# A change to a kernel

A Trainium2 kernel in raw Bass. Each change is traced through the code before it is run; then its result is given, and at the end why.

## The inputs

From the reference program:

~~~python
kernel_name = 'mk_seq_postln_d1_jaxref_r8_54e6e2'
_drawn_inputs = setup_inputs
def setup_inputs(seed: int=0):
    np.random.seed(seed)
    _w = jnp.asarray
    def _L0_attn_setup():
        import jax, jax.numpy as jnp
        import numpy as np
        DT_MIN, DT_MAX = (0.001, 0.1)
        CHUNK = 64
        key = jax.random.key(seed)
        ks = jax.random.split(key, 8)
        b, L, D = (2, 512, 128)
        d_inner, d_state, nheads, K = (256, 128, 32, 4)
        conv_dim = d_inner + 2 * d_state
        d_in_proj = 2 * d_inner + 2 * d_state + nheads
        f32 = jnp.float32
        return {'x': jax.random.normal(ks[0], (b, L, D), f32), 'in_proj_w': jax.random.normal(ks[1], (d_in_proj, D), f32) * D ** (-0.5), 'conv_w': jax.random.normal(ks[2], (conv_dim, K), f32) * 0.3, 'conv_b': jnp.zeros((conv_dim,), f32), 'dt_bias': jax.random.normal(ks[3], (nheads,), f32) * 0.5, 'A_log': jnp.log(jax.random.uniform(ks[4], (nheads,), f32, 1.0, 16.0)), 'D_skip': jnp.ones((nheads,), f32), 'norm_w': jnp.ones((d_inner,), f32), 'out_proj_w': jax.random.normal(ks[5], (D, d_inner), f32) * d_inner ** (-0.5), 'ln_w': jnp.ones((D,), f32), 'ln_b': jnp.zeros((D,), f32)}
    _L0_attn_in = _L0_attn_setup()
    def _L0_ffn_setup():
        import jax, jax.numpy as jnp
        import numpy as np
        B, S, H, I, E, K = (4, 256, 128, 344, 4, 2)
        key = jax.random.key(seed)
        ks = jax.random.split(key, 8)
        inv_h = 1.0 / np.sqrt(H)
        inv_i = 1.0 / np.sqrt(I)
        return {'x': jax.random.normal(ks[0], (B, S, H), jnp.float32), 'gate_w': jax.random.normal(ks[1], (E, H), jnp.float32) * inv_h, 'eg': jax.random.normal(ks[2], (E, I, H), jnp.float32) * inv_h, 'eu': jax.random.normal(ks[3], (E, I, H), jnp.float32) * inv_h, 'ed': jax.random.normal(ks[4], (E, H, I), jnp.float32) * inv_i, 'sg': jax.random.normal(ks[5], (I, H), jnp.float32) * inv_h, 'su': jax.random.normal(ks[6], (I, H), jnp.float32) * inv_h, 'sd': jax.random.normal(ks[7], (H, I), jnp.float32) * inv_i}
    _L0_ffn_in = _L0_ffn_setup()
    _d = {'L0_attn_x': _L0_attn_in['x'], 'L0_attn_in_proj_w': _L0_attn_in['in_proj_w'], 'L0_attn_conv_w': _L0_attn_in['conv_w'], 'L0_attn_conv_b': _L0_attn_in['conv_b'], 'L0_attn_dt_bias': _L0_attn_in['dt_bias'], 'L0_attn_A_log': _L0_attn_in['A_log'], 'L0_attn_D_skip': _L0_attn_in['D_skip'], 'L0_attn_norm_w': _L0_attn_in['norm_w'], 'L0_attn_out_proj_w': _L0_attn_in['out_proj_w'], 'L0_attn_ln_w': _L0_attn_in['ln_w'], 'L0_attn_ln_b': _L0_attn_in['ln_b'], 'L0_ffn_gate_w': _L0_ffn_in['gate_w'], 'L0_ffn_eg': _L0_ffn_in['eg'], 'L0_ffn_eu': _L0_ffn_in['eu'], 'L0_ffn_ed': _L0_ffn_in['ed'], 'L0_ffn_sg': _L0_ffn_in['sg'], 'L0_ffn_su': _L0_ffn_in['su'], 'L0_ffn_sd': _L0_ffn_in['sd']}
    _x0 = _d['L0_attn_x']
    _d['L0_attn_x'] = jax.random.normal(jax.random.fold_in(jax.random.key(seed), 1), (8, 256, 128), dtype=_x0.dtype)
    del _x0
    return _d
def setup_inputs(seed=0):
    import zlib
    import numpy as np
    out = dict(_drawn_inputs(seed))
    spreads = {'L0_attn_conv_b': (0.0, 0.1),
     'L0_attn_D_skip': (1.0, 0.2),
     'L0_attn_norm_w': (1.0, 0.2),
     'L0_attn_ln_w': (1.0, 0.2),
     'L0_attn_ln_b': (0.0, 0.1)}
    factors = {}
    for name, (base, spread) in spreads.items():
        noise = np.random.default_rng([zlib.crc32(name.encode()), seed]).standard_normal(out[name].shape)
        drawn = base * np.exp(spread * noise) if base else spread * noise
        out[name] = jnp.asarray(drawn.astype(out[name].dtype))
    for name, factor in factors.items():
        out[name] = (out[name] * factor).astype(out[name].dtype)
    return out
~~~

## The kernel

This version passes the check below. Parts that the changes do not touch are left out, as marked.

~~~python
from contextlib import ExitStack
import numpy as np
import concourse.bass as bass
from concourse import mybir
F32 = mybir.dt.float32
F32R = mybir.dt.float32r
ALU = mybir.AluOpType
ACT = mybir.ActivationFunctionType
P = 128
NB, L, D = 8, 256, 128
NT = L // P
Q = 64
NC = L // Q
NH, HD = 32, 8
DI = NH * HD
NP = NH // 2
K = 4
DT_MIN, DT_MAX = 0.001, 0.1
EPS = 1e-5
E, I = 4, 344
NE = E + 1
HC = [(0, 128), (128, 128), (256, 88)]
BT = 512
NBLK = NB * L // BT
NR = 64 + 4 * NC
PADW = 96 * NH // 4
class Batch:
    def __init__(self, k, par, half):
        self.k, self.par, self.half = k, par, half
        self.first = isinstance(k, int) and k == 0
        self.early = isinstance(k, int) and k < 2
def mamba_moe(nc, a, out):
    with ExitStack() as ctx:
        def sb(name, shape, dt=F32):
            return ctx.enter_context(nc.sbuf_tensor(name, shape, dt))
        def sem(name):
            return ctx.enter_context(nc.semaphore(name))
        def view(t, part, nparts, off, dims):
            row = 1
            for n in t.shape[1:]:
                row *= n
            return bass.AP(t, part * row + off, [[row, nparts], *dims])
        sums_d = [nc.dram_tensor(f"sums_d{p}", [64, NC, Q], F32, kind="Internal").ap() for p in range(2)]
        bank = [ctx.enter_context(nc.psum_tensor(f"bank{i}", [P, 512], F32)) for i in range(8)]
# ... lines 45 to 50 left out
        ident = sb("ident", [P, P])
        tril = sb("tril", [P, Q])
        negpar = sb("negpar", [64, 2])
        reset = sb("reset", [64, L])
        selE = sb("selE", [64, DI], F32R)
        ones4_f = sb("ones4_f", [NR, NC, P])
        hilo = sb("hilo", [2, 2])
        ones = sb("ones", [P, 2])
        ones32 = sb("ones32", [32, P])
        cw_b = sb("cw_b", [P, K, 512])
        w_cv = sb("w_cv", [P, 320])
        w_hi = sb("w_hi", [P, 320], F32R)
        w_lo = sb("w_lo", [P, 320], F32R)
        cv_hi = sb("cv_hi", [P, K, 512], F32R)
        cv_lo = sb("cv_lo", [P, K, 512], F32R)
        cb_r = sb("cb_r", [2, 512], F32R)
        ones_r = sb("ones_r", [2, L], F32R)
        dtb = sb("dtb", [64, 1])
        dtb_h = sb("dtb_h", [64, 1])
        alog = sb("alog", [64, 1])
        aexp = sb("aexp", [64, 1])
        aneg = sb("aneg", [64, 1])
        dskip = sb("dskip", [P, 2])
        nw = sb("nw", [P, 2])
        wo = sb("wo", [P, 2, D])
        lnw = sb("lnw", [P, D])
        lnb = sb("lnb", [P, D])
# ... lines 78 to 97 left out
        neg = [sb(f"neg{p}", [NR, NC, 2, Q], F32R) for p in range(2)]
        mov = [sb(f"mov{p}", [NR, NP * Q], F32R) for p in range(2)]
# ... lines 100 to 108 left out
        xpad = sb("xpad", [P, NC, PADW])
# ... lines 110 to 113 left out
        sel_f, selE_f = ee[0:64, :, :].rearrange("p a n -> p (a n)"), mm[0:64, 0, 0:DI]
        st = sb("st", [P, 3, DI])
        stm = sb("stm", [P, DI])
        yo = sb("yo", [P, 2, L])
        yv = sb("yv", [P, 2, L])
        yf = sb("yf", [P, 2, L])
        ysq = sb("ysq", [P, 2, L])
        cb_f, cb_h, cb_s = (t[0:2, :, :].rearrange("r m l -> r (m l)") for t in (yo, yv, ysq))
        xx = sb("xx", [P, 2, NT, D])
        bn = sb("bn", [P, NT, 6])
        mv = sb("mv", [P, NT, 2])
# ... lines 125 to 137 left out
        x1 = sb("x1", [P, NB * NT, D])
        x1_flat = x1[:, :, :].rearrange("p t d -> p (t d)")
        w_raw, gu_f = x1_flat[:, 0:832], x1_flat[:, 0:NE * I]
        wo_f = x1_flat[:, NE * I:NE * I + 2 * D].rearrange("p (g d) -> p g d", g=2)
        x1h = sb("x1h", [D, NB * L], F32R)
        x1l = sb("x1l", [D, NB * L], F32R)
        lg = sb("lg", [P, NB * NT, E])
        s_w = sem("weights_loaded")
        s_w2 = sem("ffn_weights_loaded")
        s_gu = sem("gate_loaded")
        s_up = sem("up_loaded")
        s_xin = [sem(f"x_loaded{p}") for p in range(2)]
        s_su = sem("setup_vector")
        s_sua = sem("setup_scalar")
        s_sup = sem("setup_pool")
        s_ps = sem("pool_setup_step")
        s_xh = sem("x_high")
        s_xl = sem("x_low")
        s_dtp = sem("dt_in_psum")
        s_xp = sem("xbc_z_in_psum")
# ... lines 158 to 207 left out
        s_lp = sem("logits_in_psum")
        s_lg = sem("logits_kept")
        s_gp = sem("gate_in_psum")
        s_uo = sem("up_in_psum")
# ... lines 212 to 227 left out
        NTT = NB * NT
# ... lines 229 to 236 left out
        cts = sb("cts", [P, NTT])
        comb = sb("comb", [P, NTT, E])
        block = ctx.enter_context(nc.Block())
        N_W = 19
        N_PS = 13
        @block.sync
        def _(sp):
            def load_x(b):
                at, once = (x if isinstance(x, int) else sp.snap(x) for x in (b.k * (D * L), b.k - 1))
                if not b.early:
                    sp.wait_ge(s_xh, once)
                    sp.wait_ge(s_xl, once)
                    sp.wait_ge(s_x2x, once)
                sp.dma_start(xTf[:, b.par, :], bass.AP(a["xT"].tensor, at, [[L, D], [1, L]])).then_inc(s_xin[b.par], 16)
                sp.dma_start(xtok[:, b.par, :, :], bass.AP(a["x"].tensor, at, [[D, P], [P * D, NT], [1, D]])).then_inc(s_xin[b.par], 16)
            def flatten(b):
                made, sent = (x if isinstance(x, int) else sp.snap(x) for x in (b.k + 1, 16 * (b.k + 1)))
                sp.wait_ge(s_ah, made)
                sp.wait_ge(s_al, made)
                if not b.early:
                    sp.wait_ge(s_g, b.k)
                if b.early and not b.first:
                    sp.wait_ge(s_ps, N_PS)
                if b.first:
                    sp.wait_ge(s_ps, N_PS)
                sp.dma_start(sums_d[b.par].rearrange("h c q -> h (c q)"), a_hl[:, :].bitcast(F32)).then_inc(s_fw, 16)
                sp.wait_ge(s_fw, sent)
                for part in range(2):
                    for h2 in range(2):
                        row = 64 + NC * (2 * part + h2)
                        dst = mov[b.par][row:row + NC, :].bitcast(F32).rearrange("c (h q) -> c h q", q=Q)
                        src = sums_d[b.par][32 * part:32 * part + 32].rearrange("(h g) c q -> g c h q", g=2)[h2]
                        sp.dma_start(dst, src).then_inc(s_fl[b.par], 16)
            sp.dma_start(w_raw[:, 0:800], a["in_wT"]).then_inc(s_w, 16)
            sp.dma_start(w_raw[:, 800:832], a["in_wT"][:, 768:800]).then_inc(s_w, 16)
            load_x(Batch(0, 0, 0))
            sp.dma_start(cw_b[:, :, :], a["cwT"].rearrange("(o k) c -> o k c", o=1).broadcast_to([P, K, 512])).then_inc(s_w, 16)
            for r in range(2):
                sp.dma_start(yo[r:r + 1, :, :].rearrange("r m l -> r (m l)"), a["cb"]).then_inc(s_w, 16)
                sp.dma_start(dtb[32 * r:32 * r + 32, :], a["dtb"]).then_inc(s_w, 16)
                sp.dma_start(alog[32 * r:32 * r + 32, :], a["alog"]).then_inc(s_w, 16)
            for dst, name in ((ident, "c_ident"), (tril, "c_tril"), (negpar, "c_negpar"), (reset, "c_reset"),
                              (selE_f, "c_selE"), (sel_f, "c_sel"), (hilo, "c_hilo"), (nw, "nw"), (dskip, "dskip")):
                sp.dma_start(dst[:, :], a[name]).then_inc(s_w, 16)
            sp.dma_start(ones4_f[64:NR, :, :], a["c_ones4"]).then_inc(s_w, 16)
            load_x(Batch(1, 1, 0))
            sp.dma_start(wo_f[:, :, :], a["woT"].rearrange("(g p) d -> p g d", p=P)).then_inc(s_w2, 16)
            sp.dma_start(lnw[:, :], a["lnw"].broadcast_to([P, D])).then_inc(s_w2, 16)
            sp.dma_start(lnb[:, :], a["lnb"].broadcast_to([P, D])).then_inc(s_w2, 16)
            sp.dma_start(gw[:, :], a["gwT"]).then_inc(s_w2, 16)
            flatten(Batch(0, 0, 0))
            sp.wait_ge(s_su, 4)
            sp.dma_start(gu_f[:, 0:E * I], a["egT"]).then_inc(s_gu, 16)
            sp.dma_start(gu_f[:, E * I:], a["sgT"]).then_inc(s_gu, 16)
            for c, (h0, hn) in enumerate(HC):
                sp.dma_start(wd[0:hn, 0:E, c, :], a["edT"][:, h0:h0 + hn, :].rearrange("e i d -> i e d")).then_inc(s_w2, 16)
                sp.dma_start(wd[0:hn, E, c, :], a["sdT"][h0:h0 + hn, :]).then_inc(s_out if c == len(HC) - 1 else s_w2, 16)
            sp.wait_ge(s_sua, 4)
            sp.wait_ge(s_sup, 1)
            sp.dma_start(gu_f[:, 0:E * I], a["euT"]).then_inc(s_up, 16)
            sp.dma_start(gu_f[:, E * I:], a["suT"]).then_inc(s_up, 16)
            flatten(Batch(1, 1, 0))
            def body(b, nxt, nxt2, prv):
                if nxt2:
                    load_x(nxt2)
                if nxt and not nxt.early:
                    flatten(nxt)
# ... lines 304 to 313 left out
        def schedule(pieces, eng):
            def body(b, nxt, prv):
                pieces(b, nxt, prv)
            b = [Batch(k, k % 2, k // 2) for k in range(NB)]
            body(None, b[0], None)
            body(b[0], b[1], None)
            with eng.Fori(0, NB // 2 - 1) as i:
                k0, k1, k2, k3 = (Batch(2 * i + n, n % 2, i + n // 2) for n in range(4))
                body(k1, k2, k0)
                body(k2, k3, k1)
            body(b[7], None, b[6])
            body(None, None, b[7])
        @block.tensor
        def _(pe):
            def mm3(dst, hi, lo, rhi, rlo, first, last):
                pe.matmul(dst, hi, rhi, start=first, stop=False)
                pe.matmul(dst, hi, rlo, start=False, stop=False)
                return pe.matmul(dst, lo, rhi, start=False, stop=last)
# ... lines 332 to 342 left out
            def conv(b, dst, chunks):
                for m, ch in enumerate(chunks):
                    o = dst[:, m * L:(m + 1) * L]
                    for t in range(K):
                        c = slice(ch * P, ch * P + P)
                        mm3(o, cv_hi[:, t, c], cv_lo[:, t, c], xTh[b.par][:, t:t + L], xTl[b.par][:, t:t + L], t == 0, False)
                    ins = pe.matmul(o, cb_r[:, ch * P:ch * P + P], ones_r[:, :], start=False, stop=True)
                ins.then_inc(s_xp, 1)
            def x_proj(b):
                if b.first:
                    pe.wait_ge(s_su, 5)
                    pe.wait_ge(s_sua, 3)
                    pe.wait_ge(s_ps, N_PS)
                else:
                    pe.wait_ge(s_pad, 4 * b.k - 2)
                    pe.wait_ge(s_xd, 2 * b.k - 1)
                conv(b, ps_b, (0, 1))
            def bc_proj(b):
                pe.wait_ge(s_td, b.k + 1)
                conv(b, ps_a, (2, 3))
            def z_proj(b):
                pe.wait_ge(s_sl, 3 * b.k + 1)
                h, l = xTh[b.par][:, K - 1:], xTl[b.par][:, K - 1:]
                for m in range(2):
                    c = slice(m * P, m * P + P)
                    ins = mm3(ps_b[:, m * L:(m + 1) * L], w_hi[:, c], w_lo[:, c], h, l, True, True)
                ins.then_inc(s_xp, 1)
            def turn_dt(b):
                pe.wait_ge(s_sl, 3 * b.k + 2)
                pe.wait_ge(s_d2, b.k + 1)
                pe.wait_ge(s_dg, b.k + 1)
                pe.matmul(ps_a[:, 0:64], dd2[:, 0, :, :].rearrange("h a q -> h (a q)"), ident[0:64, 0:64], start=True, stop=True)
                for c in range(1, NC):
                    pe.transpose(ps_a[:, c * 64:c * 64 + 64], dd2[:, c, :, :].rearrange("h a q -> h (a q)"), ident[0:64, 0:64])
                pe.matmul(ps_a[:, 256:320], ones32[:, :], ddiag[:, :, :], start=True, stop=True).then_inc(s_ddp, 1)
            def turn_b(b):
                pe.wait_ge(s_sl, 3 * b.k + 3)
                pe.matmul(ps_b[0:Q, 0:P], bc[b.par][:, 0, 0:Q], ident[:, :], start=True, stop=True)
                for c in range(1, 3):
                    ins = pe.transpose(ps_b[0:Q, c * P:c * P + P], bc[b.par][:, 0, c * Q:c * Q + Q], ident[:, :])
                ins.then_inc(s_btp, 1)
            def spread_exp(b):
                pe.wait_ge(s_ddt, b.k + 1)
                pe.wait_ge(s_eh, b.k + 1)
                pe.wait_ge(s_el, b.k + 1)
                if b.first:
                    pe.wait_ge(s_ps, N_PS)
                for m in range(2):
                    ins = pe.matmul(ps_a[:, m * L:(m + 1) * L], selE[:, m * P:(m + 1) * P], e_hl[:, :], start=True, stop=True)
                ins.then_inc(s_ebp, 1)
            def turn_x(b):
                pe.wait_ge(s_bt, b.k + 1)
                pe.wait_ge(s_x2, 2 * (b.k + 1))
                for c in range(NC):
                    dst = ps_b if c < 2 else ps_a
                    if c == 2:
                        pe.wait_ge(s_eb, b.k + 1)
                    for m in range(2):
                        ins = pe.transpose(dst[:, (c % 2) * DI + m * P:(c % 2) * DI + (m + 1) * P],
                                           xs2[:, m, c, :, :].rearrange("h a q -> h (a q)"), ident[:, :])
                    if c % 2:
                        ins.then_inc(s_xtp, 1)
# ... lines 405 to 466 left out
            def logits(b):
                pe.wait_ge(s_x1f, 2 * (b.k + 1))
                for t in range(NT):
                    ins = pe.matmul(ps_gl[:, 256 + t * E:256 + (t + 1) * E], x1Tf[:, t * P:(t + 1) * P], gw[:, :], start=True, stop=True)
                ins.then_inc(s_lp, 1)
            def pieces(b, nxt, prv):
                if b:
                    g_of(b)
                    seg(b, 0)
                    seg(b, 1)
                if prv:
                    project(prv)
                if nxt:
                    dt_proj(nxt)
                    x_proj(nxt)
                if b:
                    y_in(b, 0)
                    seg(b, 2)
                    y_in(b, 1)
                    seg(b, 3)
                if nxt:
                    bc_proj(nxt)
                if b:
                    y_in(b, 2)
                    seg(b, 4)
                    state(b, 0)
                    y_in(b, 3)
                    seg(b, 5)
                if nxt:
                    z_proj(nxt)
                if prv:
                    turn_x1(prv)
                if b:
                    state(b, 1)
                    y_in(b, 4)
                    seg(b, 6)
                    y_in(b, 5)
                    seg(b, 7)
                    state(b, 2)
                if prv:
                    logits(prv)
                if nxt:
                    turn_dt(nxt)
                    turn_b(nxt)
                if b:
                    y_in(b, 6)
                    y_in(b, 7)
                    y_out(b)
                if nxt:
                    spread_exp(nxt)
                    turn_x(nxt)
            pe.wait_ge(s_su, 1)
            schedule(pieces, pe)
            pe.wait_ge(s_sua, 6)
            pe.wait_ge(s_sup, 2)
            pe.wait_ge(s_x1l, NB)
            steps = [(e, c) for e in ([E] + list(range(E))) for c in range(len(HC))]
            NS = len(steps)
# ... lines 525 to 534 left out
            def down(n, s):
                e, c = steps[s]
                hn = HC[c][1]
                o = s // len(HC)
                pe.wait_ge(s_h, n * NS + s + 1)
                if c == 0:
                    pe.wait_ge(s_ac, n * 17 + 1 + (1 + 4 * (o - 2) if o >= 2 else 0))
                for t in range(4):
                    ins = pe.matmul(bank[6 + o % 2][:, t * D:(t + 1) * D], hh[0:hn, s % 3, t * P:(t + 1) * P], wd[0:hn, e, c, :],
                                    start=(c == 0 and t == 0), stop=(c == len(HC) - 1), skip_group_check=True)
                ins.then_inc(s_dn, 1)
# ... lines 546 to 550 left out
                        down(n, s - 2)
        @block.scalar
        def _(act):
            act.wait_ge(s_w, 16 * N_W)
            act.activation(aexp[:, :], alog[:, :], ACT.Exp).then_inc(s_sua, 1)
            act.wait_ge(s_su, 1)
            act.activation(w_hi[:, :], w_cv[:, :], ACT.Copy).then_inc(s_sua, 1)
            act.wait_ge(s_su, 4)
            act.activation(cv_hi[:, :, :], cw_b[:, :, :], ACT.Copy).then_inc(s_sua, 1)
            def x_high(b):
                act.wait_ge(s_xin[b.par], 32 * (b.half + 1))
                if not b.early:
                    act.wait_ge(s_xp, 3 * (b.k - 1))
                if b.first:
                    act.wait_ge(s_ps, N_PS)
                act.activation(xTh[b.par][:, K - 1:], xTf[:, b.par, :], ACT.Copy).then_inc(s_xh, 1)
            def dt_tanh(b):
                act.wait_ge(s_dtp, b.k + 1)
                if b.first:
                    act.wait_ge(s_su, 3)
                else:
                    act.wait_ge(s_dt, 3 * b.k - 2)
                act.activation(tdt[:, :], ps_a[0:64, 0:L], ACT.Tanh, bias=dtb_h[:, 0:1], scale=0.5).then_inc(s_td, 1)
            def silu_tanh(b, n, src):
                act.wait_ge(s_xp, 3 * b.k + n + 1)
                if not b.first:
                    act.wait_ge(s_sl, 3 * (b.k - 1) + n + 1)
                act.activation(th[:, n, :], src[:, :], ACT.Tanh).then_inc(s_th, 1)
# ... lines 579 to 618 left out
            def decays(b, n):
                act.wait_ge(s_sg, 8 * b.k + n + 1)
                if not (b.first and n < 2):
                    act.wait_ge(s_m, 8 * b.k + n - 1)
                act.activation(ee[:, n % 2, :], ps_seg[n % 2][:, :], ACT.Exp).then_inc(s_e, 1)
            def y_square(b):
                act.wait_ge(s_y, 5 * (b.k + 1))
                if not b.first:
                    act.wait_ge(s_op, b.k)
                act.activation(ysq[:, :, :], yf[:, :, :], ACT.Square).then_inc(s_sq, 1)
            def x1_turned(b):
                act.wait_ge(s_x1p, b.k + 1)
                act.activation(x1Tf[:, :], ps_gl[:, 0:L], ACT.Copy).then_inc(s_x1f, 1)
                act.activation(x1h[:, bass.ds(b.k * L, L)], ps_gl[:, 0:L], ACT.Copy).then_inc(s_x1f, 1)
            def keep_logits(b):
                act.wait_ge(s_lp, b.k + 1)
                act.activation(lg[:, bass.ds(b.k * NT, NT), :], ps_gl[:, 256:256 + NT * E], ACT.Copy).then_inc(s_lg, 1)
            def pieces(b, nxt, prv):
                if nxt:
                    x_high(nxt)
                if b:
                    decays(b, 0)
                    decays(b, 1)
                if nxt:
                    dt_tanh(nxt)
                if b:
                    decays(b, 2)
                if nxt:
                    silu_tanh(nxt, 0, ps_b)
                if b:
                    decays(b, 3)
                if nxt:
                    exps(nxt)
                    silu_tanh(nxt, 1, ps_a)
                    double(nxt, "x")
                if b:
                    decays(b, 4)
                    decays(b, 5)
                if nxt:
                    silu_tanh(nxt, 2, ps_b)
                    double(nxt, "b")
                    double(nxt, "dt")
                if prv:
                    x1_turned(prv)
                if b:
                    decays(b, 6)
                    decays(b, 7)
                if prv:
                    keep_logits(prv)
                if nxt:
                    copies(nxt)
                if b:
                    y_square(b)
            def once():
                act.wait_ge(s_gu, 32)
                act.activation(g_hi[:, :], gu_f[:, :], ACT.Copy).then_inc(s_sua, 1)
# ... lines 675 to 688 left out
            NS = NE * len(HC)
# ... lines 690 to 695 left out
                    act.activation(sg[0:hn, s % 3, :], bank[s % 3][0:hn, :], ACT.Silu).then_inc(s_si, 1)
        @block.vector
        def _(dve):
            dve.wait_ge(s_w, 16 * N_W)
            dve.tensor_scalar(w_cv[:, 0:256], w_raw[:, 0:256], 0.5, None, ALU.mult)
            dve.tensor_scalar(w_cv[:, 256:320], w_raw[:, 768:832], 1.0, None, ALU.mult).then_inc(s_su, 1)
            dve.wait_ge(s_sua, 2)
            dve.tensor_tensor(w_lo[:, :], w_cv[:, :], w_hi[:, :].bitcast(F32), ALU.subtract).then_inc(s_su, 1)
            dve.tensor_scalar(dtb_h[:, :], dtb[:, :], 0.5, None, ALU.mult)
            dve.tensor_scalar(aneg[:, :], aexp[:, :], -1.0, None, ALU.mult).then_inc(s_su, 1)
            dve.scalar_tensor_tensor(out=cw_b[:, :, :], in0=cw_b[:, :, :], scalar=0.5,
                                     in1=view(x1, 0, P, 256, [[0, K], [1, 512]]), op0=ALU.mult, op1=ALU.mult).then_inc(s_su, 1)
            dve.wait_ge(s_sua, 3)
            dve.tensor_tensor(cv_lo[:, :, :], cw_b[:, :, :], cv_hi[:, :, :].bitcast(F32), ALU.subtract).then_inc(s_su, 1)
            def dt_chain(b):
                dve.wait_ge(s_td, b.k + 1)
                if not b.first:
                    dve.wait_ge(s_ddp, b.k)
                dve.tensor_scalar(dd[:, :], tdt[:, :], (DT_MAX - DT_MIN) / 2, (DT_MAX + DT_MIN) / 2, ALU.mult, ALU.add).then_inc(s_dt, 1)
                dve.wait_ge(s_dt, 3 * b.k + 1)
                dve.tensor_scalar(dA[:, :], dd[:, :], aneg[:, 0:1], None, ALU.mult).then_inc(s_dt, 1)
                dve.wait_ge(s_dt, 3 * b.k + 2)
                if not b.first:
                    dve.wait_ge(s_al, b.k)
                    dve.wait_ge(s_df, b.k)
                    dve.wait_ge(s_et, b.k)
                dve.tensor_tensor_scan(acum[:, :], reset[:, :], dA[:, :], 0.0, ALU.mult, ALU.add).then_inc(s_dt, 1)
            def silu(b, n, src, dst):
                dve.wait_ge(s_th, 3 * b.k + n + 1)
                if not b.early:
                    if n == 0:
                        dve.wait_ge(s_xtp, 2 * (b.k - 1))
                    if n == 1:
                        dve.wait_ge(s_yo, b.k - 1)
                        dve.wait_ge(s_btp, b.k - 1)
                    dve.wait_ge(s_y, 5 * (b.k - 1))
                dve.scalar_tensor_tensor(out=dst[b.par][:, :, :].rearrange("p a l -> p (a l)"), in0=th[:, n, :], scalar=1.0,
                                         in1=src[:, :], op0=ALU.add, op1=ALU.mult).then_inc(s_sl, 1)
            def pad_x(b, g):
                src = ps_b if g == 0 else ps_a
                dve.wait_ge(s_xtp, 2 * b.k + g + 1)
                if g == 0:
                    dve.wait_ge(s_ddt, b.k + 1)
                    if b.first:
                        dve.wait_ge(s_ps, N_PS)
                    else:
                        dve.wait_ge(s_yd, 8 * b.k)
                        dve.wait_ge(s_st, 3 * b.k)
# ... lines 744 to 824 left out
            def norm_d(b):
                dve.wait_ge(s_pw, 2 * b.k + 2)
                for t in range(NT):
                    dve.tensor_scalar(x1c[:, b.par, t, :], rr[:, t, :], mv2[:, t, 0:1], s2[:, t:t + 1], ALU.subtract, ALU.mult).then_inc(s_x1, 1)
                dve.memset(m1[:, 0:1], 0.0).then_inc(s_ln, 1)
            def pieces(b, nxt, prv):
                if b:
                    g_mask(b)
                    m_of(b, 0)
                if prv:
                    norm_a(prv)
                if b:
                    m_of(b, 1)
                if nxt:
                    dt_chain(nxt)
                if prv:
                    norm_b(prv)
                if b:
                    m_of(b, 2)
                if nxt:
                    silu(nxt, 0, ps_b, xs)
                if prv:
                    norm_c(prv)
                if b:
                    m_of(b, 3)
                    state(b, 0)
                if prv:
                    norm_d(prv)
                if nxt:
                    silu(nxt, 1, ps_a, bc)
                if b:
                    m_of(b, 4)
                    state(b, 1)
                    m_of(b, 5)
                if nxt:
                    silu(nxt, 2, ps_b, sz)
                if b:
                    m_of(b, 6)
                    state(b, 2)
                    m_of(b, 7)
                    y_of(b)
                if nxt:
                    pad_x(nxt, 0)
                    pad_x(nxt, 1)
# ... lines 869 to 871 left out
            def did(ins):
                nonlocal steps
                steps += 1
                ins.then_inc(s_cb, 1)
                dve.wait_ge(s_cb, steps)
            def over_e(t):
                return view(t, 0, P, 0, [[1, NTT], [0, E]])
            did(dve.tensor_reduce(cmx[:, :], lg[:, :, :], mybir.AxisListType.X, ALU.max))
            did(dve.tensor_tensor(cpr[:, :, :], lg[:, :, :], over_e(cmx), ALU.subtract))
            dve.wait_ge(s_sua, 6)
            did(dve.tensor_reduce(csm[:, :], cex[:, :, :], mybir.AxisListType.X, ALU.add))
            did(dve.reciprocal(crc[:, :], csm[:, :]))
            did(dve.tensor_tensor(cpr[:, :, :], cex[:, :, :], over_e(crc), ALU.mult))
# ... lines 885 to 897 left out
            NS = NE * len(HC)
# ... lines 899 to 937 left out
        def _(pool):
            steps = 0
            def step(ins):
                nonlocal steps
                steps += 1
                ins.then_inc(s_ps, 1)
                pool.wait_ge(s_ps, steps)
            for p in range(2):
                pool.memset(xTh[p][:, 0:K - 1].bitcast(F32), 0.0)
                pool.memset(xTl[p][:, 0:K - 1].bitcast(F32), 0.0)
            pool.memset(xpad[:, :, :], 0.0)
            pool.memset(ones[:, :], 1.0)
            pool.memset(mhalf[:, :], -0.5)
            step(pool.memset(pause[:, :], 0.0))
            step(pool.memset(ones32[:, :], 1.0))
            step(pool.memset(ones_r[:, :].bitcast(F32), 1.0))
            pool.wait_ge(s_w, 16 * N_W)
            for p in range(2):
                step(pool.tensor_copy(neg[p][64:NR, :, :, :].rearrange("r c h q -> r (c h q)"), ones4_f[64:NR, :, :].rearrange("r c n -> r (c n)")))
                step(pool.tensor_copy(mov[p][0:64, :], sel_f))
            step(pool.tensor_copy(selE[:, :], selE_f))
            step(pool.tensor_scalar(cb_s, cb_f, 0.5, None, ALU.mult))
            step(pool.tensor_copy(cb_r[:, :], cb_s))
            step(pool.tensor_scalar(cb_h, cb_r[:, :].bitcast(F32), hilo[:, 0:1], None, ALU.mult))
            step(pool.tensor_scalar(cb_s, cb_s, hilo[:, 1:2], None, ALU.mult))
            step(pool.tensor_tensor(cb_r[:, :], cb_s, cb_h, ALU.add))
            def x_low(b):
                pool.wait_ge(s_xh, b.k + 1)
                if not b.early:
                    pool.wait_ge(s_xp, 3 * (b.k - 1))
                pool.tensor_tensor(xTl[b.par][:, K - 1:], xTf[:, b.par, :], xTh[b.par][:, K - 1:].bitcast(F32), ALU.subtract).then_inc(s_xl, 1)
            def sums(b):
                pool.wait_ge(s_dt, 3 * (b.k + 1))
                if not b.first:
                    pool.wait_ge(s_fw, 16 * b.k)
                pool.tensor_tensor(view(adif, 0, 64, 0, [[Q, NC], [1, Q]]), view(acum, 0, 64, Q - 1, [[Q, NC], [0, Q]]),
                                   view(acum, 0, 64, 0, [[Q, NC], [1, Q]]), ALU.subtract).then_inc(s_df, 1)
                pool.tensor_copy(a_hl[:, :], acum[:, :]).then_inc(s_ah, 1)
                pool.wait_ge(s_ah, b.k + 1)
                pool.wait_ge(s_df, b.k + 1)
                pool.tensor_tensor(a_hl[32:64, :], acum[32:64, :], a_hl[32:64, :].bitcast(F32), ALU.subtract).then_inc(s_al, 1)
                pool.wait_ge(s_al, b.k + 1)
                if not b.early:
                    pool.wait_ge(s_sg, 8 * (b.k - 1))
                pool.tensor_tensor(neg[b.par][0:64, :, :, :], view(a_hl, 0, 64, 0, [[Q, NC], [0, 2], [1, Q]]).bitcast(F32),
                                   view(negpar, 0, 64, 0, [[0, NC], [1, 2], [0, Q]]), ALU.mult).then_inc(s_ng, 1)
            def exp_parts(b):
                pool.wait_ge(s_et, b.k + 1)
# ... lines 986 to 994 left out
                pool.tensor_tensor(dd[32:64, :], dd[32:64, :], adif[32:64, :], ALU.mult).then_inc(s_dd, 1)
                pool.tensor_tensor(e_hl[32:64, :], eT[32:64, :], e_hl[32:64, :].bitcast(F32), ALU.subtract).then_inc(s_el, 1)
                pool.wait_ge(s_el, b.k + 1)
                pool.wait_ge(s_dd, b.k + 1)
            def double_x(b):
                if b.first:
                    pool.wait_ge(s_w2, 16 * 9)
                pool.wait_ge(s_xin[b.par], 32 * (b.half + 1))
                if not b.early:
                    pool.wait_ge(s_ln, 11 * (b.k - 1))
                pool.tensor_tensor(xx[:, b.par, :, :], xtok[:, b.par, :, :], xtok[:, b.par, :, :], ALU.add).then_inc(s_x2x, 1)
                pool.wait_ge(s_x2x, b.k + 1)
                pool.tensor_tensor(xx[:, b.par, :, :], xx[:, b.par, :, :], view(lnb, 0, P, 0, [[0, NT], [1, D]]), ALU.add).then_inc(s_xx, 1)
            def power_a(b):
                pool.wait_ge(s_ln, 11 * b.k + 6)
                pool.tensor_tensor(s1[:, :], w1[:, :], mhalf[:, 0:NT], ALU.pow).then_inc(s_pw, 1)
            def power_b(b):
                pool.wait_ge(s_f2, 5 * (b.k + 1))
                pool.tensor_tensor(s2[:, :], w2[:, :], mhalf[:, 0:NT], ALU.pow).then_inc(s_pw, 1)
            def keep_x1(b):
                pool.wait_ge(s_x1, 2 * (b.k + 1))
                pool.tensor_copy(x1[:, bass.ds(b.k * NT, NT), :], x1c[:, b.par, :, :]).then_inc(s_kp, 1)
            def x1_low(b):
                pool.wait_ge(s_x1f, 2 * (b.k + 1))
                pool.tensor_tensor(x1l[:, bass.ds(b.k * L, L)], x1Tf[:, :], x1h[:, bass.ds(b.k * L, L)].bitcast(F32), ALU.subtract).then_inc(s_x1l, 1)
            def pieces(b, nxt, prv):
                if nxt:
                    x_low(nxt)
                if prv:
                    power_a(prv)
                if nxt:
                    sums(nxt)
                if prv:
                    power_b(prv)
                if nxt:
                    exp_parts(nxt)
                    double_x(nxt)
                if prv:
                    keep_x1(prv)
                    x1_low(prv)
            b = [Batch(k, k % 2, k // 2) for k in range(NB)]
            pieces(None, b[0], None)
            pool.wait_ge(s_w2, 16 * 9)
            for m in range(2):
                pool.tensor_scalar(wo[:, m, :], wo_f[:, m, :], nw[:, m:m + 1], None, ALU.mult)
            pool.wait_ge(s_sua, 4)
            pool.tensor_tensor(g_lo[:, :], gu_f[:, :], g_hi[:, :].bitcast(F32), ALU.subtract).then_inc(s_sup, 1)
            pieces(b[0], b[1], None)
            pool.wait_ge(s_sua, 5)
            pool.tensor_tensor(u_lo[:, :], gu_f[:, :], u_hi[:, :].bitcast(F32), ALU.subtract).then_inc(s_sup, 1)
            with pool.Fori(0, NB // 2 - 1) as i:
                k0, k1, k2, k3 = (Batch(2 * i + n, n % 2, i + n // 2) for n in range(4))
# ... lines 1047 to 1053 left out
def constants():
# ... lines 1055 to 1057 left out
    selE = (h[:, None] == np.arange(DI)[None, :] // HD).astype(np.float32)
# ... lines 1059 to 1062 left out
    return {
# ... lines 1064 to 1066 left out
        "c_reset": np.tile((np.arange(L) % Q != 0).astype(np.float32), (64, 1)),
# ... lines 1068 to 1072 left out
def kernel(**inputs):
# ... lines 1074 to 1088 left out
    for name, x in arrays.items():
        data[f"in_{name}"] = np.ascontiguousarray(x)
        aps[name] = nc.dram_tensor(f"in_{name}", x.shape, _mybir.dt.from_np(x.dtype), kind="ExternalInput").ap()
    out = nc.dram_tensor("out_0", (NB * L, D), _mybir.dt.float32, kind="ExternalOutput").ap()
# ... lines 1093 to 1096 left out
~~~

## The check

Each version is built for the chip and then run in the instruction-level simulator with its race detector on. The run must end, and the outputs must be finite and agree with the reference within bounds. A version can fail by a data race, a semaphore race, a deadlock, NaN or inf, wrong values, a read of memory that it has not written, or a refusal by the build. The simulator fills memory that was never written with NaN and refuses most reads of bytes that still belong to an earlier tile. The race detector takes semaphore waits and drains, with what follows from them, as order. Queue order serves between TensorE's matmuls and transposes, except in the row-tile case below; on another engine it does not order a compute instruction's write after an earlier compute instruction's read, whatever the distance. It also counts as data races, when nothing orders them, two engines on one PSUM bank and 32-partition quadrant, reads included; two matmuls from different row tiles of one tiling mode into one bank and quadrant; and two Pool instructions in which different Q7 cores both read or both write the same 16 partitions, the cores being counted from each operand's start partition. A wait on an engine's compute instruction covers its earlier compute instructions. Most reads of SBUF or PSUM bytes last written under another tensor's name are refused, padding included.

## Change 1, to the kernel above

~~~diff
--- before.py
+++ after.py
@@ -63,6 +63,7 @@
         w_lo = sb("w_lo", [P, 320], F32R)
         cv_hi = sb("cv_hi", [P, K, 512], F32R)
         cv_lo = sb("cv_lo", [P, K, 512], F32R)
+        cb_s = sb("cb_s", [2, 512], F32R)
         cb_r = sb("cb_r", [2, 512], F32R)
         ones_r = sb("ones_r", [2, L], F32R)
         dtb = sb("dtb", [64, 1])
@@ -118,7 +119,7 @@
         yv = sb("yv", [P, 2, L])
         yf = sb("yf", [P, 2, L])
         ysq = sb("ysq", [P, 2, L])
-        cb_f, cb_h, cb_s = (t[0:2, :, :].rearrange("r m l -> r (m l)") for t in (yo, yv, ysq))
+        cb_f, cb_h = (t[0:2, :, :].rearrange("r m l -> r (m l)") for t in (yo, yv))
         xx = sb("xx", [P, 2, NT, D])
         bn = sb("bn", [P, NT, 6])
         mv = sb("mv", [P, NT, 2])
@@ -142,7 +143,10 @@
         x1h = sb("x1h", [D, NB * L], F32R)
         x1l = sb("x1l", [D, NB * L], F32R)
         lg = sb("lg", [P, NB * NT, E])
-        s_w = sem("weights_loaded")
+        s_wi = sem("projections_weights_loaded")
+        s_wc = sem("taps_loaded")
+        s_ws = sem("small_weights_loaded")
+        s_w = sem("constants_loaded")
         s_w2 = sem("ffn_weights_loaded")
         s_gu = sem("gate_loaded")
         s_up = sem("up_loaded")
@@ -151,6 +155,8 @@
         s_sua = sem("setup_scalar")
         s_sup = sem("setup_pool")
         s_ps = sem("pool_setup_step")
+        s_sr = sem("constant_rows")
+        s_pz = sem("x_padding_zero")
         s_xh = sem("x_high")
         s_xl = sem("x_low")
         s_dtp = sem("dt_in_psum")
@@ -237,8 +243,8 @@
         cts = sb("cts", [P, NTT])
         comb = sb("comb", [P, NTT, E])
         block = ctx.enter_context(nc.Block())
-        N_W = 19
-        N_PS = 13
+        N_W = 9
+        N_PS = 3
         @block.sync
         def _(sp):
             def load_x(b):
@@ -255,10 +261,6 @@
                 sp.wait_ge(s_al, made)
                 if not b.early:
                     sp.wait_ge(s_g, b.k)
-                if b.early and not b.first:
-                    sp.wait_ge(s_ps, N_PS)
-                if b.first:
-                    sp.wait_ge(s_ps, N_PS)
                 sp.dma_start(sums_d[b.par].rearrange("h c q -> h (c q)"), a_hl[:, :].bitcast(F32)).then_inc(s_fw, 16)
                 sp.wait_ge(s_fw, sent)
                 for part in range(2):
@@ -267,16 +269,13 @@
                         dst = mov[b.par][row:row + NC, :].bitcast(F32).rearrange("c (h q) -> c h q", q=Q)
                         src = sums_d[b.par][32 * part:32 * part + 32].rearrange("(h g) c q -> g c h q", g=2)[h2]
                         sp.dma_start(dst, src).then_inc(s_fl[b.par], 16)
-            sp.dma_start(w_raw[:, 0:800], a["in_wT"]).then_inc(s_w, 16)
-            sp.dma_start(w_raw[:, 800:832], a["in_wT"][:, 768:800]).then_inc(s_w, 16)
+            sp.dma_start(w_raw[:, 0:256], a["in_wT"][:, 0:256]).then_inc(s_wi, 16)
+            for r in range(2):
+                sp.dma_start(w_raw[:, 768 + 32 * r:800 + 32 * r], a["in_wT"][:, 768:800]).then_inc(s_wi, 16)
             load_x(Batch(0, 0, 0))
-            sp.dma_start(cw_b[:, :, :], a["cwT"].rearrange("(o k) c -> o k c", o=1).broadcast_to([P, K, 512])).then_inc(s_w, 16)
-            for r in range(2):
-                sp.dma_start(yo[r:r + 1, :, :].rearrange("r m l -> r (m l)"), a["cb"]).then_inc(s_w, 16)
-                sp.dma_start(dtb[32 * r:32 * r + 32, :], a["dtb"]).then_inc(s_w, 16)
-                sp.dma_start(alog[32 * r:32 * r + 32, :], a["alog"]).then_inc(s_w, 16)
-            for dst, name in ((ident, "c_ident"), (tril, "c_tril"), (negpar, "c_negpar"), (reset, "c_reset"),
-                              (selE_f, "c_selE"), (sel_f, "c_sel"), (hilo, "c_hilo"), (nw, "nw"), (dskip, "dskip")):
+            sp.dma_start(w_raw[:, 256:768], a["in_wT"][:, 256:768]).then_inc(s_wc, 16)
+            for dst, name in ((negpar, "c_negpar"), (reset, "c_reset"), (ident, "c_ident"), (tril, "c_tril"),
+                              (sel_f, "c_sel"), (selE_f, "c_selE"), (nw, "nw"), (dskip, "dskip")):
                 sp.dma_start(dst[:, :], a[name]).then_inc(s_w, 16)
             sp.dma_start(ones4_f[64:NR, :, :], a["c_ones4"]).then_inc(s_w, 16)
             load_x(Batch(1, 1, 0))
@@ -285,13 +284,13 @@
             sp.dma_start(lnb[:, :], a["lnb"].broadcast_to([P, D])).then_inc(s_w2, 16)
             sp.dma_start(gw[:, :], a["gwT"]).then_inc(s_w2, 16)
             flatten(Batch(0, 0, 0))
-            sp.wait_ge(s_su, 4)
+            sp.wait_ge(s_su, 5)
             sp.dma_start(gu_f[:, 0:E * I], a["egT"]).then_inc(s_gu, 16)
             sp.dma_start(gu_f[:, E * I:], a["sgT"]).then_inc(s_gu, 16)
             for c, (h0, hn) in enumerate(HC):
                 sp.dma_start(wd[0:hn, 0:E, c, :], a["edT"][:, h0:h0 + hn, :].rearrange("e i d -> i e d")).then_inc(s_w2, 16)
                 sp.dma_start(wd[0:hn, E, c, :], a["sdT"][h0:h0 + hn, :]).then_inc(s_out if c == len(HC) - 1 else s_w2, 16)
-            sp.wait_ge(s_sua, 4)
+            sp.wait_ge(s_sua, 6)
             sp.wait_ge(s_sup, 1)
             sp.dma_start(gu_f[:, 0:E * I], a["euT"]).then_inc(s_up, 16)
             sp.dma_start(gu_f[:, E * I:], a["suT"]).then_inc(s_up, 16)
@@ -350,14 +349,17 @@
                 ins.then_inc(s_xp, 1)
             def x_proj(b):
                 if b.first:
-                    pe.wait_ge(s_su, 5)
-                    pe.wait_ge(s_sua, 3)
+                    pe.wait_ge(s_su, 8)
+                    pe.wait_ge(s_sua, 4)
                     pe.wait_ge(s_ps, N_PS)
                 else:
                     pe.wait_ge(s_pad, 4 * b.k - 2)
                     pe.wait_ge(s_xd, 2 * b.k - 1)
                 conv(b, ps_b, (0, 1))
             def bc_proj(b):
+                if b.first:
+                    pe.wait_ge(s_su, 9)
+                    pe.wait_ge(s_sua, 5)
                 pe.wait_ge(s_td, b.k + 1)
                 conv(b, ps_a, (2, 3))
             def z_proj(b):
@@ -371,6 +373,8 @@
                 pe.wait_ge(s_sl, 3 * b.k + 2)
                 pe.wait_ge(s_d2, b.k + 1)
                 pe.wait_ge(s_dg, b.k + 1)
+                if b.first:
+                    pe.wait_ge(s_w, 16 * N_W)
                 pe.matmul(ps_a[:, 0:64], dd2[:, 0, :, :].rearrange("h a q -> h (a q)"), ident[0:64, 0:64], start=True, stop=True)
                 for c in range(1, NC):
                     pe.transpose(ps_a[:, c * 64:c * 64 + 64], dd2[:, c, :, :].rearrange("h a q -> h (a q)"), ident[0:64, 0:64])
@@ -386,7 +390,7 @@
                 pe.wait_ge(s_eh, b.k + 1)
                 pe.wait_ge(s_el, b.k + 1)
                 if b.first:
-                    pe.wait_ge(s_ps, N_PS)
+                    pe.wait_ge(s_sr, 5)
                 for m in range(2):
                     ins = pe.matmul(ps_a[:, m * L:(m + 1) * L], selE[:, m * P:(m + 1) * P], e_hl[:, :], start=True, stop=True)
                 ins.then_inc(s_ebp, 1)
@@ -517,7 +521,7 @@
                     turn_x(nxt)
             pe.wait_ge(s_su, 1)
             schedule(pieces, pe)
-            pe.wait_ge(s_sua, 6)
+            pe.wait_ge(s_sua, 7)
             pe.wait_ge(s_sup, 2)
             pe.wait_ge(s_x1l, NB)
             steps = [(e, c) for e in ([E] + list(range(E))) for c in range(len(HC))]
@@ -551,18 +555,33 @@
                         down(n, s - 2)
         @block.scalar
         def _(act):
-            act.wait_ge(s_w, 16 * N_W)
+            for r in range(2):
+                act.dma_start(alog[32 * r:32 * r + 32, :], a["alog"]).then_inc(s_ws, 16)
+                act.dma_start(dtb[32 * r:32 * r + 32, :], a["dtb"]).then_inc(s_ws, 16)
+                act.dma_start(cw_b[:, :, 256 * r:256 * r + 256], a["cwT"][:, 256 * r:256 * r + 256].rearrange("(o k) c -> o k c", o=1).broadcast_to([P, K, 256])).then_inc(s_wc, 16)
+            for r in range(2):
+                act.dma_start(yo[r:r + 1, :, :].rearrange("r m l -> r (m l)"), a["cb"]).then_inc(s_ws, 16)
+            act.dma_start(hilo[:, :], a["c_hilo"]).then_inc(s_ws, 16)
+            act.wait_ge(s_ws, 16 * 7)
             act.activation(aexp[:, :], alog[:, :], ACT.Exp).then_inc(s_sua, 1)
             act.wait_ge(s_su, 1)
             act.activation(w_hi[:, :], w_cv[:, :], ACT.Copy).then_inc(s_sua, 1)
-            act.wait_ge(s_su, 4)
-            act.activation(cv_hi[:, :, :], cw_b[:, :, :], ACT.Copy).then_inc(s_sua, 1)
+            act.activation(cb_s[:, :], cb_f, ACT.Copy, scale=0.5).then_inc(s_sua, 1)
+            def setup_conv():
+                for m in range(2):
+                    act.wait_ge(s_su, 4 + m)
+                    act.activation(cv_hi[:, :, m * 256:m * 256 + 256], cw_b[:, :, m * 256:m * 256 + 256], ACT.Copy).then_inc(s_sua, 1)
+            def setup_rows():
+                act.wait_ge(s_w, 16 * N_W)
+                for p in range(2):
+                    act.activation(neg[p][64:NR, :, :, :].rearrange("r c h q -> r (c h q)"), ones4_f[64:NR, :, :].rearrange("r c n -> r (c n)"),
+                                   ACT.Copy).then_inc(s_sr, 1)
+                    act.activation(mov[p][0:64, :], sel_f, ACT.Copy).then_inc(s_sr, 1)
+                act.activation(selE[:, :], selE_f, ACT.Copy).then_inc(s_sr, 1)
             def x_high(b):
                 act.wait_ge(s_xin[b.par], 32 * (b.half + 1))
                 if not b.early:
                     act.wait_ge(s_xp, 3 * (b.k - 1))
-                if b.first:
-                    act.wait_ge(s_ps, N_PS)
                 act.activation(xTh[b.par][:, K - 1:], xTf[:, b.par, :], ACT.Copy).then_inc(s_xh, 1)
             def dt_tanh(b):
                 act.wait_ge(s_dtp, b.k + 1)
@@ -636,11 +655,15 @@
             def pieces(b, nxt, prv):
                 if nxt:
                     x_high(nxt)
+                    if nxt.first:
+                        setup_conv()
                 if b:
                     decays(b, 0)
                     decays(b, 1)
                 if nxt:
                     dt_tanh(nxt)
+                    if nxt.first:
+                        setup_rows()
                 if b:
                     decays(b, 2)
                 if nxt:
@@ -696,17 +719,25 @@
                     act.activation(sg[0:hn, s % 3, :], bank[s % 3][0:hn, :], ACT.Silu).then_inc(s_si, 1)
         @block.vector
         def _(dve):
-            dve.wait_ge(s_w, 16 * N_W)
-            dve.tensor_scalar(w_cv[:, 0:256], w_raw[:, 0:256], 0.5, None, ALU.mult)
-            dve.tensor_scalar(w_cv[:, 256:320], w_raw[:, 768:832], 1.0, None, ALU.mult).then_inc(s_su, 1)
+            dve.wait_ge(s_wi, 16 * 3)
+            dve.tensor_scalar(w_cv[:, 256:320], w_raw[:, 768:832], 1.0, None, ALU.mult)
+            dve.tensor_scalar(w_cv[:, 0:256], w_raw[:, 0:256], 0.5, None, ALU.mult).then_inc(s_su, 1)
             dve.wait_ge(s_sua, 2)
             dve.tensor_tensor(w_lo[:, :], w_cv[:, :], w_hi[:, :].bitcast(F32), ALU.subtract).then_inc(s_su, 1)
+            dve.wait_ge(s_ws, 16 * 7)
             dve.tensor_scalar(dtb_h[:, :], dtb[:, :], 0.5, None, ALU.mult)
             dve.tensor_scalar(aneg[:, :], aexp[:, :], -1.0, None, ALU.mult).then_inc(s_su, 1)
-            dve.scalar_tensor_tensor(out=cw_b[:, :, :], in0=cw_b[:, :, :], scalar=0.5,
-                                     in1=view(x1, 0, P, 256, [[0, K], [1, 512]]), op0=ALU.mult, op1=ALU.mult).then_inc(s_su, 1)
-            dve.wait_ge(s_sua, 3)
-            dve.tensor_tensor(cv_lo[:, :, :], cw_b[:, :, :], cv_hi[:, :, :].bitcast(F32), ALU.subtract).then_inc(s_su, 1)
+            dve.wait_ge(s_wc, 16 * 3)
+            for m in range(2):
+                dve.scalar_tensor_tensor(out=cw_b[:, :, m * 256:m * 256 + 256], in0=cw_b[:, :, m * 256:m * 256 + 256], scalar=0.5,
+                                         in1=view(x1, 0, P, 256 + m * 256, [[0, K], [1, 256]]), op0=ALU.mult, op1=ALU.mult).then_inc(s_su, 1)
+            dve.tensor_scalar(cb_h, cb_f, hilo[:, 1:2], 0.5, ALU.mult, ALU.mult).then_inc(s_su, 1)
+            dve.wait_ge(s_sua, 4)
+            dve.tensor_tensor(cv_lo[:, :, 0:256], cw_b[:, :, 0:256], cv_hi[:, :, 0:256].bitcast(F32), ALU.subtract).then_inc(s_su, 1)
+            dve.wait_ge(s_su, 6)
+            dve.scalar_tensor_tensor(out=cb_r[:, :], in0=cb_s[:, :].bitcast(F32), scalar=hilo[:, 0:1], in1=cb_h, op0=ALU.mult, op1=ALU.add).then_inc(s_su, 1)
+            dve.wait_ge(s_sua, 5)
+            dve.tensor_tensor(cv_lo[:, :, 256:512], cw_b[:, :, 256:512], cv_hi[:, :, 256:512].bitcast(F32), ALU.subtract).then_inc(s_su, 1)
             def dt_chain(b):
                 dve.wait_ge(s_td, b.k + 1)
                 if not b.first:
@@ -719,6 +750,8 @@
                     dve.wait_ge(s_al, b.k)
                     dve.wait_ge(s_df, b.k)
                     dve.wait_ge(s_et, b.k)
+                if b.first:
+                    dve.wait_ge(s_w, 16 * N_W)
                 dve.tensor_tensor_scan(acum[:, :], reset[:, :], dA[:, :], 0.0, ALU.mult, ALU.add).then_inc(s_dt, 1)
             def silu(b, n, src, dst):
                 dve.wait_ge(s_th, 3 * b.k + n + 1)
@@ -737,7 +770,7 @@
                 if g == 0:
                     dve.wait_ge(s_ddt, b.k + 1)
                     if b.first:
-                        dve.wait_ge(s_ps, N_PS)
+                        dve.wait_ge(s_pz, 1)
                     else:
                         dve.wait_ge(s_yd, 8 * b.k)
                         dve.wait_ge(s_st, 3 * b.k)
@@ -878,7 +911,7 @@
                 return view(t, 0, P, 0, [[1, NTT], [0, E]])
             did(dve.tensor_reduce(cmx[:, :], lg[:, :, :], mybir.AxisListType.X, ALU.max))
             did(dve.tensor_tensor(cpr[:, :, :], lg[:, :, :], over_e(cmx), ALU.subtract))
-            dve.wait_ge(s_sua, 6)
+            dve.wait_ge(s_sua, 8)
             did(dve.tensor_reduce(csm[:, :], cex[:, :, :], mybir.AxisListType.X, ALU.add))
             did(dve.reciprocal(crc[:, :], csm[:, :]))
             did(dve.tensor_tensor(cpr[:, :, :], cex[:, :, :], over_e(crc), ALU.mult))
@@ -945,22 +978,12 @@
             for p in range(2):
                 pool.memset(xTh[p][:, 0:K - 1].bitcast(F32), 0.0)
                 pool.memset(xTl[p][:, 0:K - 1].bitcast(F32), 0.0)
-            pool.memset(xpad[:, :, :], 0.0)
             pool.memset(ones[:, :], 1.0)
             pool.memset(mhalf[:, :], -0.5)
             step(pool.memset(pause[:, :], 0.0))
+            step(pool.memset(ones_r[:, :].bitcast(F32), 1.0))
             step(pool.memset(ones32[:, :], 1.0))
-            step(pool.memset(ones_r[:, :].bitcast(F32), 1.0))
-            pool.wait_ge(s_w, 16 * N_W)
-            for p in range(2):
-                step(pool.tensor_copy(neg[p][64:NR, :, :, :].rearrange("r c h q -> r (c h q)"), ones4_f[64:NR, :, :].rearrange("r c n -> r (c n)")))
-                step(pool.tensor_copy(mov[p][0:64, :], sel_f))
-            step(pool.tensor_copy(selE[:, :], selE_f))
-            step(pool.tensor_scalar(cb_s, cb_f, 0.5, None, ALU.mult))
-            step(pool.tensor_copy(cb_r[:, :], cb_s))
-            step(pool.tensor_scalar(cb_h, cb_r[:, :].bitcast(F32), hilo[:, 0:1], None, ALU.mult))
-            step(pool.tensor_scalar(cb_s, cb_s, hilo[:, 1:2], None, ALU.mult))
-            step(pool.tensor_tensor(cb_r[:, :], cb_s, cb_h, ALU.add))
+            pool.memset(xpad[:, :, :], 0.0).then_inc(s_pz, 1)
             def x_low(b):
                 pool.wait_ge(s_xh, b.k + 1)
                 if not b.early:
@@ -977,6 +1000,8 @@
                 pool.wait_ge(s_df, b.k + 1)
                 pool.tensor_tensor(a_hl[32:64, :], acum[32:64, :], a_hl[32:64, :].bitcast(F32), ALU.subtract).then_inc(s_al, 1)
                 pool.wait_ge(s_al, b.k + 1)
+                if b.first:
+                    pool.wait_ge(s_w, 16 * N_W)
                 if not b.early:
                     pool.wait_ge(s_sg, 8 * (b.k - 1))
                 pool.tensor_tensor(neg[b.par][0:64, :, :, :], view(a_hl, 0, 64, 0, [[Q, NC], [0, 2], [1, Q]]).bitcast(F32),
@@ -1037,10 +1062,10 @@
             pool.wait_ge(s_w2, 16 * 9)
             for m in range(2):
                 pool.tensor_scalar(wo[:, m, :], wo_f[:, m, :], nw[:, m:m + 1], None, ALU.mult)
-            pool.wait_ge(s_sua, 4)
+            pool.wait_ge(s_sua, 6)
             pool.tensor_tensor(g_lo[:, :], gu_f[:, :], g_hi[:, :].bitcast(F32), ALU.subtract).then_inc(s_sup, 1)
             pieces(b[0], b[1], None)
-            pool.wait_ge(s_sua, 5)
+            pool.wait_ge(s_sua, 7)
             pool.tensor_tensor(u_lo[:, :], gu_f[:, :], u_hi[:, :].bitcast(F32), ALU.subtract).then_inc(s_sup, 1)
             with pool.Fori(0, NB // 2 - 1) as i:
                 k0, k1, k2, k3 = (Batch(2 * i + n, n % 2, i + n // 2) for n in range(4))
~~~

### Trace

1. The hunks, in order.
   - New tensor `cb_s` [2,512] F32R; the `ysq` alias for it goes.
   - New semaphores `s_wi`, `s_wc`, `s_ws`, `s_sr`, `s_pz`; `N_W` 19→9, `N_PS` 13→3.
   - `flatten` loses its `s_ps` waits. Sync loads are split and reordered, and some move to the scalar queue.
   - Sync waits: `s_su` 4→5, `s_sua` 4→6.
   - PE: `x_proj` waits 8/4/3, `bc_proj` first waits 9/5, `turn_dt` waits `s_w`, `spread_exp` waits `s_sr` 5, and the wait before the experts goes `s_sua` 6→7.
   - Scalar: its own loads, `cb_s`, halved `cv_hi`, `setup_rows`; `x_high` loses `s_ps`.
   - Vector: halved taps, `cb_h`, `cb_r`, waits on `s_w` and `s_pz`, and `s_sua` 6→8 before the `cex` reduce.
   - Pool: copies and bias arithmetic removed, `xpad` memset moved last, wait on `s_w` in `sums`, `s_sua` 4→6 and 5→7.

2. DMA counts. `s_wi`: one load plus two = 3, waited at 48. `s_wc`: one on sync, two on scalar = 3, waited at 48. `s_ws`: 2 alog, 2 dtb, 2 cb, 1 hilo = 7, waited at 112. `s_w`: eight in the tuple loop plus `ones4_f` = 9, waited at 144. `s_w2` stays 4+5 = 9. Every wait takes the full total, which the Trainium skill's DMA page requires for landed data.

3. Vector `s_su`: 1 `w_cv`, 2 `w_lo`, 3 `aneg`, 4 and 5 the `cw_b` halves, 6 `cb_h`, 7 `cv_lo` low half, 8 `cb_r`, 9 `cv_lo` high half. `gu_f` overwrites the `w_raw` bytes after `sp.wait_ge(s_su, 5)`; the last reader of `w_raw` is increment 5. `x_proj` reads chunks 0 and 1 (columns 0..255) plus `cb_r`, hence 8. `bc_proj` reads columns 256..511, hence 9. These agree.

4. Scalar `s_sua`: 1 `aexp`, 2 `w_hi`, 3 `cb_s`, 4 and 5 the `cv_hi` halves, 6 `g_hi`. Before the change the order was `aexp`, `w_hi`, `cv_hi`, `g_hi` = 4, `u_hi` = 5 (the Pool wait before `u_lo`), `cex` = 6 (the vector wait before reducing `cex`). Two increments were added, so `u_hi` = 7 and `cex` = 8. Pool's 6 and 7 and vector's 8 fit. PE moved 6→7, that is from `cex` to `u_hi`. Step 9 follows this.

5. Bias values. The old code gave `cb_r = round(x)*hilo0 + x*hilo1` with x = 0.5·cb. The new `cb_h` is `cb_f * hilo1 * 0.5`, and `cb_r = cb_s*hilo0 + cb_h` with `cb_s` rounded by the F32R output. The formula is unchanged. `dve.wait_ge(s_su, 6)` orders the read of `cb_h`; `s_sua` 4 covers `cb_s` at 3. `cb_f` and `hilo` are covered by `s_ws`. For `aexp`, the earlier `s_sua` 2 serves. The `cw_b` read in `cv_lo` follows the vector write through scalar's `s_su` wait and back through `s_sua`.

6. Constants that used to be behind the opening waits. `reset`: vector waits `s_w` before the scan, and the printed later vector code comes behind it, `tril` included. `negpar` and `nw`: Pool waits `s_w` in `sums`. `ident`: PE waits `s_w` in `turn_dt`, ahead of `turn_b` and `turn_x`. `neg`, `mov`, `selE`: five increments of `s_sr`, waited by PE in `spread_exp` before any `seg`. Does `decays(b0, 0)` overwrite `ee` while `sel_f` is still being read on the same engine? It waits `s_sg` >= 1, produced by PE after PE took `s_sr` >= 5, so the chain closes. `mm` is vector-written only with batch 0's exponentials, behind that same chain by the printed piece order, though `m_of` is omitted.

7. Removed waits. `flatten` writes `mov` from row 64 up, while scalar writes rows 0..63: disjoint. `x_high` writes columns from `K - 1`, while the padding memsets write 0..K-2; PE's `s_ps` >= 3 covers those memsets and `ones_r`, `ones32`. `xpad`: vector waits `s_pz`. Pool's former write of `neg` rows 64 up is gone.

8. Deadlock? Sync issues all nine `s_w` loads before its first blocking wait. Scalar issues its own loads before waiting `s_ws`. `setup_conv` needs `s_su` 4 and 5, which need `s_sua` 2 and `s_wc`. Vector then needs `s_sua` 4 and 5, which scalar gives before `dt_tanh`. There is no cycle. Two KiB are added per partition; the total cannot be formed from the printed lines.

9. The PE wait before the experts. What did 6 cover that 7 does not? The last PE piece call is `pieces(None, None, b7)`: `project`, `turn_x1`, `logits(b7)`. `logits` writes `ps_gl[:, 256:264]` and raises `s_lp` to 8. Scalar's last calls are `x1_turned(b7)`, then `keep_logits(b7)`, which waits `s_lp` >= 8 and reads `ps_gl`. In scalar order `cex` comes after `keep_logits(b7)`, because it consumes `cpr`, built from the whole of `lg`. The old `s_sua` >= 6 therefore held PE until that PSUM read was finished.

10. Does anything printed replace it? `s_sua` >= 7 is met by `u_hi`, which Pool needs before it enters its `Fori`, many batches earlier. `s_sup` >= 2 is equally early. `s_x1l` >= 8 comes from Pool's `x1_low(b7)`, which waits `s_x1f` >= 16, raised by `x1_turned(b7)`, before `keep_logits(b7)`. So all three waits can be met while `keep_logits(b7)` is still waiting for or reading `ps_gl`.

11. Which banks does PE write next? The silu line shows gate outputs in `bank[s % 3]`. `down` uses banks 6 and 7 and waits `s_h`, which depends on the scalar Silu and so on scalar work after `keep_logits`. `down(n, s - 2)` trails by two steps, so the gate matmuls of steps 0, 1, 2 reach banks 0, 1, 2, and the up matmuls other banks, probably 3 to 5, before any such wait. The map of `ps_gl` to a bank (lines 45 to 50) and the gate/up code (lines 525 to 534) are left out. If `ps_gl` is outside 6 and 7, and no `s_lg` wait sits there, PE writes a bank and quadrant that scalar reads. The Trainium skill's PSUM page names this a collision whatever the columns.

12. Weighing. Counts, values and setup ordering close. The one open place is PE's wait at 7, which no longer covers the last `ps_gl` read. `s_lp` to `keep_logits` and PE's next matmuls start from the same point with no printed order between them. The forecast is a data race on a PSUM bank at the end of the schedule; the omitted bank map or a hidden `s_lg` wait could still let it pass.

Verdict before the run: it fails with a data race (chance of passing: 39 in 100).

### Result

The version failed with a data race.

~~~text
PsumBankConflict: PSUM bank conflict (core 0): Activation READ(bank4) and the earlier PE WRITE(bank4) both use PSUM bank 4, partitions 0-31, and nothing orders them: the earlier instruction is PE instruction #1420 and engine Activation is only synchronized with PE instructions through #1408.
Prior Instruction I-1272 :  PE Matmult out=[dt.float32@bank4_set:[[512, 128], [1, 512]]] in=[dt.float32r@x1h_set:R[PE_tmp_1257][[2048, 128], [1, 512]], dt.float32r@u_lo_set+1504:[[1720, 128], [1, 128]]] start_tensor_calc=False stop_tensor_calc=True tile_size=(128, 128) tile_position=(0, 0)  update:S[up_in_psum]++1
Current Instruction I-1919 : ACT Activation wait:S[logits_in_psum]>=8 out=[dt.float32@lg_set+56:[[64, 128], [1, 8]]] in=[dt.float32@bank4_set+256:[[512, 128], [1, 8]], 0, 1, 0] func=ActivationFunctionType.Copy  update:S[logits_kept]++1
~~~

## Trying a fix

Steps 9 to 11 found it: I-1919 is `keep_logits` for batch 7 (`lg` offset 56), and PE #1420 is an up matmul rewriting `bank4`. PE's `s_sua` wait must reach 8, `cex`, which restores the old order past every reader of the logits.

~~~diff
--- before.py
+++ after.py
@@ -522,5 +522,5 @@
             pe.wait_ge(s_su, 1)
             schedule(pieces, pe)
-            pe.wait_ge(s_sua, 7)
+            pe.wait_ge(s_sua, 8)
             pe.wait_ge(s_sup, 2)
             pe.wait_ge(s_x1l, NB)
~~~

The eighth scalar increment comes from `cex`, issued after `keep_logits` of batch 7, so the bank is read before PE's expert matmuls start. No cycle appears: `cex` needs only `lg` and the vector subtraction, as with 6 before the change. The setup and all earlier batches have already run without complaint. What remains is a fault in the expert part that the first one hid, which is unlikely because its waits are otherwise unchanged. Chance of passing: 93 in 100.

The patched version passed the check.

The run confirms that waiting for `cex` closes the race and that the check finds no second fault behind it; nothing ran on a chip. The patch restores the old order but asks more than the bank read needs: `pe.wait_ge(s_lg, NB)` would name `keep_logits` itself. It also puts PE's expert start behind the vector maximum and subtraction and `cex`, as before the change. That `cex` is issued after batch 7's `keep_logits` and "needs only `lg` and the vector subtraction" was inferred, since its line and its wait are left out.

## Why change 1 failed

A counted wait on an engine's compute instruction protects that engine's compute instructions that precede the one its number names. Before change 1, PE's 6 named `cex`; because `cex` consumed a value built from all of `lg`, that wait also covered the last PSUM read, which no other wait protected.

The Trainium skill's PSUM page says a TensorE write meeting a ScalarE read on one bank and quadrant raises `PSUM_COLLISION`, mostly with wrong data for the reader. A chip is exposed whenever the two meet, and also when the matmul comes first: it writes all 512 columns of the bank, so the read would take its result for the logits.

The trace in hindsight. The forecast was right, and by the true cause; steps 4, 9 and 10 decided it and hold.

Step 11 guessed the up matmuls' banks, "probably 3 to 5", and left open where `ps_gl` lies. The message settles both for this pair: each is in bank 4. The operand offset 1504 is 4·344 + 128, the second chunk of expert `E`, so this is step 1 of the expert steps, likely before any `down`, though part of that loop is left out.

The run also settles the doubt about a hidden `s_lg` wait: none held this matmul back. The patched version passed with the wait at 8, which agrees with step 4's count for `cex`. Steps 9 and 11 leaned on the left-out `cex`, bank map and gate/up code; step 6 leaned on `m_of`.

To carry over. When increments of a counting semaphore are added, removed or moved, recompute for every waiter which instruction its old value named, and check what else that wait protected, such as a last PSUM read before the bank is reused.
